# A change to a kernel

A Trainium2 kernel in raw Bass. Each change is traced through the code before it is run; then its result is given, and at the end why.

## The inputs

From the reference program:

~~~python
kernel_name = 'mk_vit_tower_d1_tok_img256_r4_5933b8'
~~~

The reference program's inputs, by name, type and shape:

~~~text
x: float32 [64, 1, 96, 96]
L0_tok_weight: float32 [1600, 64]
L0_tok_bias: float32 [64]
L0_attn_ln1_g: float32 [64]
L0_attn_ln1_b: float32 [64]
L0_attn_qkv_w: float32 [64, 192]
L0_attn_qkv_b: float32 [192]
L0_attn_bias_table: float32 [1023]
L0_attn_scale: float32 []
L0_attn_proj_w: float32 [64, 64]
L0_attn_proj_b: float32 [64]
L0_attn_ln2_g: float32 [64]
L0_attn_ln2_b: float32 [64]
L0_ffn_gate_w: float32 [64, 16]
L0_ffn_gate_b: float32 [16]
L0_ffn_w1: float32 [16, 64, 128]
L0_ffn_w2: float32 [16, 64, 128]
L0_ffn_w3: float32 [16, 128, 64]
~~~

## The kernel

This version passes the check below.

~~~python
from contextlib import ExitStack
import concourse.bass as bass
from concourse import mybir
ALU = mybir.AluOpType
ACT = mybir.ActivationFunctionType
F32 = mybir.dt.float32
F32R = mybir.dt.float32r
U32 = mybir.dt.uint32
AX_X = mybir.AxisListType.X
IMAGES, SIDE = 64, 96
PH, PW, STRIDE = 64, 25, 12
SEQ = (SIDE - PW) // STRIDE + 1
C = 64
COLS = STRIDE * (SEQ - 1) + PW
HCOLS = (COLS + 1) // 2
HSTEP = STRIDE // 2
TAPS = (PW + 1) // 2
TILE_IMAGES = 16
TOK = TILE_IMAGES * SEQ
TILES = IMAGES // TILE_IMAGES
CHUNK = 2
CHUNKS = TILES // CHUNK
CTOK = CHUNK * TOK
ALL = TILES * TOK
MASKED = -1.0e30
EXPERTS, HIDDEN, TOP = 16, 128, 2
GROUP = EXPERTS
EPS = 1e-5
FFN_COLS = 2 * GROUP * HIDDEN + GROUP * C
WARM = 9
FIRST_TAPS, FOLD_TAP = 5, 8
F = (2, 3, 5, 2)
KEEP, KEEP1 = 12, 2
PAIRS = EXPERTS // 2
LOW_ROW = 32
UPS = ([(0, p) for p in range(6)] + [(1, 0), (0, 6), (1, 1), (0, 7)] + [(1, p) for p in range(2, PAIRS)])
SMALL, SMALL_COLS = {}, 0
for _name, _rows, _n in (("tokb", 128, 1), ("ln1_b", C, 1), ("ln1_g", C, 1), ("scale", TOK, 1), ("qkv", C + 1, 3 * C),
                         ("proj", C + 1, C), ("ln2_g", C + 1, C), ("ln2_b", TOK, C), ("rel", TOK, SEQ),
                         ("gate_w", 128, EXPERTS), ("gate_b", 1, EXPERTS)):
    SMALL[_name] = (_rows, SMALL_COLS, _n)
    SMALL_COLS += _n
def vit_tower(nc, img_in, tokw_in, small_in, ffn_in, out):
    with ExitStack() as ctx:
        def sb(name, shape, dt=F32):
            return ctx.enter_context(nc.sbuf_tensor(name, shape, dt))
        def bank(name):
            return ctx.enter_context(nc.psum_tensor(name, [128, 512], F32))
        def two_banks(name):
            return ctx.enter_context(nc.psum_tensor(name, [128, 2, 512], F32))
        def sem(name):
            return ctx.enter_context(nc.semaphore(name))
        ps_up = [two_banks("ps_c"), two_banks("ps_a")]
        ps_c, ps_a = [[pair[:, c, :] for c in range(CHUNKS)] for pair in ps_up]
        ps_b = [bank(f"ps_b{c}") for c in range(CHUNKS)]
        ps_p = bank("ps_p")
        ps_d = bank("ps_d")
        ps_y = ps_d
        ps_o = [ps_p, ps_d]
        img = sb("img", [128, IMAGES, HCOLS])
        tokw = sb("tokw", [128, TAPS, C])
        small = sb("small", [128, SMALL_COLS])
        warm = sb("warm", [128, 512], mybir.dt.bfloat16)
        ident = sb("ident", [128, 128])
        fold2 = sb("fold2", [128, C])
        half_neg = sb("half_neg", [128, TILES])
        lnL = sb("lnL", [C + 1, C + 1])
        wT = sb("wT", [C, 3, C + 1])
        G = sb("G", [C + 1, C + 1])
        projm = sb("projm", [C + 1, 1])
        projX = sb("projX", [C + 1, 2 * C])
        VW = sb("VW", [C + 1, 2 * C])
        relmask = sb("relmask", [TOK, TOK])
        ones_row = sb("ones_row", [1, TOK])
        iota16 = sb("iota16", [TOK, EXPERTS])
        gT = sb("gT", [128, CHUNKS, TOK])
        h0b = sb("h0b", [TOK, TILES, C])
        y = sb("y", [TOK, TILES, C])
        yT = sb("yT", [C + 1, ALL])
        Z = sb("Z", [C + 1, ALL])
        V = sb("V", [TOK + 1, TILES, 2 * C])
        P = sb("P", [TOK, TILES, TOK + 1])
        PT = sb("PT", [TOK + 1, TILES, TOK])
        h1 = sb("h1", [TOK, TILES, C])
        x3 = sb("x3", [TOK, TILES, 2, C])
        xT = sb("xT", [128, ALL])
        stats = sb("stats", [TOK, 3, TILES, 6])
        mv = sb("mv", [TOK, 3, TILES, 2])
        ve = sb("ve", [TOK, 3, TILES])
        rstd = sb("rstd", [TOK, 3, TILES])
        nmax = sb("nmax", [TOK, TILES])
        eps_sum2 = sb("eps_sum2", [TOK, TILES])
        top8 = sb("top8", [TOK, TILES, 8])
        idx8 = sb("idx8", [TOK, TILES, 8], U32)
        gap = sb("gap", [TOK, TILES])
        tnh = sb("tnh", [TOK, TILES])
        wtop = sb("wtop", [TOK, TILES, TOP])
        hot = sb("hot", [TOK, TILES, TOP, EXPERTS])
        disp = sb("disp", [TOK, TILES, EXPERTS])
        dT = sb("dT", [LOW_ROW + EXPERTS, ALL], F32R)
        both = sb("both", [LOW_ROW + EXPERTS, PAIRS, 2, C], F32R)
        xd = sb("xd", [128, PAIRS, ALL])
        w12 = sb("w12", [128, 2, PAIRS, HIDDEN])
        w3 = sb("w3", [128, EXPERTS * C])
        sil = sb("sil", [HIDDEN, PAIRS, 2, ALL])
        hid = sb("hid", [HIDDEN, PAIRS, 2, ALL])
        ysum = sb("ysum", [128, ALL])
        res = sb("res", [TOK, TILES, C])
        def part(name):
            rows, c0, n = SMALL[name]
            return small[0:rows, c0:c0 + n]
        tokb, lnb, g1col, qkvR, projR, g2row, b2row, scale_c, rel_rows, gate_w, gate_row = (
            part(n) for n in ("tokb", "ln1_b", "ln1_g", "qkv", "proj", "ln2_g", "ln2_b", "scale", "rel",
                              "gate_w", "gate_b"))
        def up_weights(i, h, p):
            return w12[h * C:(h + 1) * C, i, p, :]
        def w3_of(e):
            return w3[:, e * C:(e + 1) * C]
        s_tokw, s_tokw2, s_small, s_out = sem("s_tokw"), sem("s_tokw2"), sem("s_small"), sem("s_out")
        s_img = [sem(f"s_img{t}") for t in range(TILES)]
        s_w, s_w3 = [sem("s_w1"), sem("s_w2")], sem("s_w3")
        warm_ready = sem("warm_ready")
        pool_const = sem("pool_const")
        ident_ready = sem("ident_ready")
        mask_ready = sem("mask_ready")
        half_ready = sem("half_ready")
        ones_ready = sem("ones_ready")
        fold_ready = sem("fold_ready")
        lnL_ready = sem("lnL_ready")
        projX_ready = sem("projX_ready")
        wT_psum, wT_ready = sem("wT_psum"), sem("wT_ready")
        GV_psum, GV_ready = sem("GV_psum"), sem("GV_ready")
        conv_done, gelu_done, h0_done = sem("conv_done"), sem("gelu_done"), sem("h0_done")
        ve_ready, rstd_ready = sem("ve_ready"), sem("rstd_ready")
        h0b_ready = sem("h0b_ready")
        y_ready, yT_psum, yT_ready = sem("y_ready"), sem("yT_psum"), sem("yT_ready")
        Z_psum, Z_ready, V_psum, V_ready = sem("Z_psum"), sem("Z_ready"), sem("V_psum"), sem("V_ready")
        score_done, max_ready, exp_done = sem("score_done"), sem("max_ready"), sem("exp_done")
        PT_psum, PT_ready = sem("PT_psum"), sem("PT_ready")
        attn_done, h1_ready, x3_ready = sem("attn_done"), sem("h1_ready"), sem("x3_ready")
        xT_psum, xT_ready = sem("xT_psum"), sem("xT_ready")
        logit_done, gap_ready, tanh_done = sem("logit_done"), sem("gap_ready"), sem("tanh_done")
        disp_ready, dT_psum, dT_high, dT_ready = sem("disp_ready"), sem("dT_psum"), sem("dT_high"), sem("dT_ready")
        both_ready, D_psum, xd_ready = sem("both_ready"), sem("D_psum"), sem("xd_ready")
        gates_up, silu_done = sem("gates_up"), sem("silu_done")
        values_up, hid_ready = sem("values_up"), sem("hid_ready")
        down_done, ysum_ready = sem("down_done"), sem("ysum_ready")
        res_psum, res_ready = sem("res_psum"), sem("res_ready")
        dve_step = sem("dve_step")
        pool_step = sem("pool_step")
        out_dst = out.rearrange("(t i) n d -> (i n) t d", t=TILES)
        block = ctx.enter_context(nc.Block())
        @block.sync
        def _(sp):
            sp.dma_start(tokw[:, 0:FIRST_TAPS, :], tokw_in[:, 0:FIRST_TAPS, :]).then_inc(s_tokw, 16)
            for t in range(TILES):
                b = slice(t * TILE_IMAGES, (t + 1) * TILE_IMAGES)
                sp.dma_start(img[:, b, :], img_in[t]).then_inc(s_img[t], 16)
                if t == CHUNK - 1:
                    sp.dma_start(tokw[:, FIRST_TAPS:TAPS, :], tokw_in[:, FIRST_TAPS:TAPS, :]).then_inc(s_tokw2, 16)
                    sp.dma_start(small[:], small_in).then_inc(s_small, 16)
            for i in range(2):
                for h in range(2):
                    rows, c0 = slice(h * C, (h + 1) * C), (i * EXPERTS + h * PAIRS) * HIDDEN
                    sp.dma_start(w12[rows, i, :, :],
                                 ffn_in[0, rows, c0:c0 + PAIRS * HIDDEN].rearrange("k (p h) -> k p h", p=PAIRS)
                                 ).then_inc(s_w[i], 16)
            sp.dma_start(w3[:], ffn_in[0, :, 2 * EXPERTS * HIDDEN:FFN_COLS]).then_inc(s_w3, 16)
            sp.wait_ge(res_ready, CHUNKS)
            sp.dma_start(out_dst, res[:]).then_inc(s_out, 16)
            sp.wait_ge(s_out, 16)
        @block.gpsimd
        def _(pool):
            n_step = [0]
            def link(ins):
                n_step[0] += 1
                ins.then_inc(pool_step, 1)
                pool.wait_ge(pool_step, n_step[0])
            nc.gpsimd.memset(half_neg[:], -0.5).then_inc(half_ready, 1)
            link(nc.gpsimd.memset(ident[:], 0.0))
            nc.gpsimd.affine_select(out=ident[:], in_=ident[:], compare_op=ALU.not_equal, fill=1.0, base=0,
                                    pattern=[[-1, 128]], channel_multiplier=1).then_inc(ident_ready, 1)
            nc.gpsimd.memset(ones_row[:], 1.0).then_inc(ones_ready, 1)
            pool.wait_ge(s_small, 16)
            rel_b = rel_rows.rearrange("p (a j) -> p a j", a=1).to_broadcast([TOK, TILE_IMAGES, SEQ])
            mask3 = relmask[:].rearrange("p (b j) -> p b j", j=SEQ)
            link(nc.gpsimd.affine_select(out=mask3, in_=rel_b, compare_op=ALU.is_ge, fill=MASKED, base=0,
                                         pattern=[[-SEQ, TILE_IMAGES], [0, SEQ]], channel_multiplier=1))
            nc.gpsimd.affine_select(out=mask3, in_=mask3, compare_op=ALU.is_ge, fill=MASKED, base=SEQ - 1,
                                    pattern=[[SEQ, TILE_IMAGES], [0, SEQ]], channel_multiplier=-1
                                    ).then_inc(mask_ready, 1)
            nc.gpsimd.iota(iota16[:], pattern=[[1, EXPERTS]], base=0, channel_multiplier=0,
                           allow_small_or_imprecise_dtypes=True).then_inc(pool_const, 1)
            def power(k, c, n):
                pool.wait_ge(ve_ready, n)
                t = slice(c * CHUNK, (c + 1) * CHUNK)
                nc.gpsimd.tensor_tensor(rstd[:, k, t], ve[:, k, t], half_neg[0:TOK, t],
                                        ALU.pow).then_inc(rstd_ready, 1)
            for n, (k, c) in enumerate(LN_ORDER):
                power(k, c, n + 1)
        @block.scalar
        def _(act):
            nc.scalar.preload_act_table(ACT.Gelu)
            act.wait_ge(s_small, 16)
            for c in range(CHUNKS):
                act.wait_ge(conv_done, c + 1)
                nc.scalar.activation(gT[:, c, :], ps_a[c][:, 0:TOK], ACT.Gelu, bias=tokb
                                     ).then_inc(gelu_done, 1)
            nc.scalar.preload_act_table(ACT.Exp)
            for c in range(CHUNKS):
                t0 = c * CHUNK
                act.wait_ge(max_ready, c + 1)
                for t in range(CHUNK):
                    nc.scalar.activation(P[:, t0 + t, 0:TOK], ps_c[c][0:TOK, t * TOK:(t + 1) * TOK], ACT.Exp,
                                         bias=nmax[:, t0 + t:t0 + t + 1],
                                         accum_out=P[:, t0 + t, TOK:TOK + 1]).then_inc(exp_done, 1)
                act.wait_ge(V_psum, c + 1)
                nc.scalar.copy(V[0:TOK, t0:t0 + CHUNK, :], ps_b[c][0:TOK, 0:CHUNK * 2 * C].rearrange(
                    "p (t n) -> p t n", t=CHUNK)).then_inc(V_ready, 1)
            nc.scalar.preload_act_table(ACT.Silu)
            for c in range(CHUNKS):
                act.wait_ge(xT_psum, c + 1)
                nc.scalar.copy(xT[:, c * CTOK:(c + 1) * CTOK], ps_b[c][:, 0:CTOK]).then_inc(xT_ready, 1)
            for p in range(PAIRS):
                act.wait_ge(gates_up, p + 1)
                nc.scalar.activation(sil[:, p, :, :], ps_up[slot_of(0, p)][:, :, 0:ALL], ACT.Silu
                                     ).then_inc(silu_done, 1)
                if p == 1:
                    act.wait_ge(gap_ready, 1)
                    nc.scalar.activation(tnh[:], gap[:], ACT.Tanh, scale=0.5).then_inc(tanh_done, 1)
                if p == 3:
                    act.wait_ge(dT_psum, 1)
                    act.wait_ge(both_ready, 3)
                    nc.scalar.copy(dT[0:EXPERTS, :], ps_p[0:EXPERTS, 0:ALL]).then_inc(dT_high, 1)
            act.wait_ge(down_done, 1)
            for c in range(CHUNKS):
                cols = slice(c * CTOK, (c + 1) * CTOK)
                nc.scalar.copy(ysum[:, cols], ps_y[:, cols]).then_inc(ysum_ready, 1)
        @block.vector
        def _(dve):
            n_step = [0]
            def step(*instructions):
                for ins in instructions:
                    n_step[0] += 1
                    ins.then_inc(dve_step, 1)
            def caught_up():
                dve.wait_ge(dve_step, n_step[0])
            def link(*instructions):
                step(*instructions)
                caught_up()
            nc.vector.memset(warm[:], 0.0).then_inc(warm_ready, 1)
            nc.vector.memset(lnL[C:C + 1, 0:C], 0.0).then_inc(lnL_ready, 1)
            nc.vector.memset(lnL[C:C + 1, C:C + 1], 1.0).then_inc(lnL_ready, 1)
            nc.vector.memset(yT[C:C + 1, :], 1.0).then_inc(lnL_ready, 1)
            dve.wait_ge(ident_ready, 1)
            nc.vector.tensor_tensor(fold2[:], ident[:, 0:C], ident[:, C:128], ALU.add).then_inc(fold_ready, 1)
            nc.vector.memset(dT[:].bitcast(F32), 0.0).then_inc(both_ready, 1)
            link(nc.vector.memset(both[:].bitcast(F32), 0.0))
            for r in (0, LOW_ROW):
                one_hot = ident[r:r + EXPERTS, r:r + EXPERTS].rearrange("k (h p a) -> k p h a", h=2, a=1)
                nc.vector.tensor_copy(both[r:r + EXPERTS, :, :, :], one_hot.to_broadcast([EXPERTS, PAIRS, 2, C])
                                      ).then_inc(both_ready, 1)
            dve.wait_ge(s_small, 16)
            nc.vector.tensor_copy(lnL[0:C, C:C + 1], lnb).then_inc(lnL_ready, 1)
            nc.vector.tensor_scalar(lnL[0:C, 0:C], ident[0:C, 0:C], g1col, None, ALU.mult
                                    ).then_inc(lnL_ready, 1)
            link(nc.vector.tensor_reduce(projm[:], projR, AX_X, ALU.add))
            link(nc.vector.tensor_scalar(projm[:], projm[:], 1.0 / C, None, ALU.mult))
            link(nc.vector.tensor_scalar(projX[:, 0:C], projR, projm[:, 0:1], None, ALU.subtract))
            nc.vector.tensor_tensor(projX[:, C:2 * C], projX[:, 0:C], g2row, ALU.mult).then_inc(projX_ready, 1)
            dve.wait_ge(wT_psum, 1)
            nc.vector.tensor_copy(wT[:], ps_p[0:C, 0:3 * (C + 1)].rearrange("p (i n) -> p i n", i=3)
                                  ).then_inc(wT_ready, 1)
            dve.wait_ge(GV_psum, 1)
            nc.vector.tensor_copy(G[:], ps_d[0:C + 1, 0:C + 1]).then_inc(GV_ready, 1)
            nc.vector.tensor_scalar(VW[:], ps_d[0:C + 1, 128:128 + 2 * C], scale_c[0:C + 1, :], None, ALU.mult
                                    ).then_inc(GV_ready, 1)
            nc.vector.tensor_copy(V[TOK:TOK + 1, :, :], projX[C:C + 1, :].rearrange("p (a n) -> p a n", a=1)
                                  .to_broadcast([1, TILES, 2 * C])).then_inc(GV_ready, 1)
            def bn(sources, k, c):
                t0 = c * CHUNK
                link(*[nc.vector.bn_stats(stats[:, k, t0 + t, :], sources[t]) for t in range(CHUNK)])
                link(*[nc.vector.bn_aggr(mv[:, k, t0 + t, :], stats[:, k, t0 + t, :]) for t in range(CHUNK)])
            def normal_stats(k, c, sources, mul, add):
                t0 = c * CHUNK
                bn(sources, k, c)
                nc.vector.tensor_scalar(ve[:, k, t0:t0 + CHUNK], mv[:, k, t0:t0 + CHUNK, 1], mul, add,
                                        ALU.mult, ALU.add).then_inc(ve_ready, 1)
            def h0_of(c):
                return [ps_a[c][0:TOK, 128 + t * C:128 + (t + 1) * C] for t in range(CHUNK)]
            def stats_in(c):
                dve.wait_ge(h0_done, c + 1)
                h0 = h0_of(c)
                normal_stats(0, c, h0, 1.0 + EPS, EPS * EPS)
                for t in range(CHUNK):
                    nc.vector.tensor_tensor(h0b[:, c * CHUNK + t, :], h0[t], b2row, ALU.add).then_inc(h0b_ready, 1)
            def norm_in(c):
                dve.wait_ge(rstd_ready, LN_ORDER.index((0, c)) + 1)
                for t in range(CHUNK):
                    g = c * CHUNK + t
                    nc.vector.tensor_scalar(y[:, g, :], h0_of(c)[t], mv[:, 0, g, 0:1], rstd[:, 0, g:g + 1],
                                            ALU.subtract, ALU.mult).then_inc(y_ready, 1)
            def copy_yT(c):
                dve.wait_ge(yT_psum, c + 1)
                nc.vector.tensor_copy(yT[0:C, c * CTOK:(c + 1) * CTOK], ps_a[c][0:C, 256:256 + CTOK]
                                      ).then_inc(yT_ready, 1)
            def copy_Z(c):
                dve.wait_ge(Z_psum, c + 1)
                nc.vector.tensor_copy(Z[:, c * CTOK:(c + 1) * CTOK], ps_a[c][0:C + 1, 0:CTOK]).then_inc(Z_ready, 1)
            def row_max(c):
                t0 = c * CHUNK
                dve.wait_ge(score_done, c + 1)
                nc.vector.tensor_reduce(nmax[:, t0:t0 + CHUNK],
                                        ps_c[c][0:TOK, 0:CTOK].rearrange("p (t m) -> p t m", t=CHUNK),
                                        AX_X, ALU.max, negate=True).then_inc(max_ready, 1)
            def square_sums(c):
                t = slice(c * CHUNK, (c + 1) * CHUNK)
                dve.wait_ge(exp_done, CHUNK * (c + 1))
                step(nc.vector.scalar_tensor_tensor(eps_sum2[:, t], P[:, t, TOK], EPS, P[:, t, TOK],
                                                    ALU.mult, ALU.mult))
            def copy_PT(c):
                t0 = c * CHUNK
                dve.wait_ge(PT_psum, c + 1)
                nc.vector.tensor_copy(PT[:, t0:t0 + CHUNK, :], ps_a[c][0:TOK + 1, 0:CTOK].rearrange(
                    "p (t m) -> p t m", t=CHUNK)).then_inc(PT_ready, 1)
            def attn_of(c):
                return [ps_o[c][0:TOK, t * 2 * C:t * 2 * C + 2 * C] for t in range(CHUNK)]
            def stats_out(c):
                dve.wait_ge(attn_done, c + 1)
                t0 = c * CHUNK
                bn([v[:, 0:C] for v in attn_of(c)], 1, c)
                nc.vector.tensor_tensor(ve[:, 1, t0:t0 + CHUNK], mv[:, 1, t0:t0 + CHUNK, 1],
                                        eps_sum2[:, t0:t0 + CHUNK], ALU.add).then_inc(ve_ready, 1)
            def residual(c):
                t0 = c * CHUNK
                dve.wait_ge(h0b_ready, CHUNK * (c + 1))
                dve.wait_ge(rstd_ready, LN_ORDER.index((1, c)) + 1)
                step(*[nc.vector.scalar_tensor_tensor(h1[:, t0 + t, :], attn_of(c)[t][:, C:2 * C],
                                                      rstd[:, 1, t0 + t:t0 + t + 1], h0b[:, t0 + t, :],
                                                      ALU.mult, ALU.add) for t in range(CHUNK)])
            def stats_x(c):
                t0 = c * CHUNK
                caught_up()
                normal_stats(2, c, [h1[:, t0 + t, :] for t in range(CHUNK)], 1.0, EPS)
            def norm_x(c):
                dve.wait_ge(rstd_ready, LN_ORDER.index((2, c)) + 1)
                for t in range(CHUNK):
                    g = c * CHUNK + t
                    nc.vector.tensor_scalar(x3[:, g, :, :], h1[:, g:g + 1, :].to_broadcast([TOK, 2, C]),
                                            mv[:, 2, g, 0:1], rstd[:, 2, g:g + 1], ALU.subtract, ALU.mult
                                            ).then_inc(x3_ready, 1)
            stats_in(0)
            norm_in(0)
            copy_yT(0)
            stats_in(1)
            copy_Z(0)
            norm_in(1)
            row_max(0)
            copy_yT(1)
            square_sums(0)
            copy_Z(1)
            copy_PT(0)
            row_max(1)
            stats_out(0)
            square_sums(1)
            copy_PT(1)
            residual(0)
            stats_out(1)
            stats_x(0)
            residual(1)
            stats_x(1)
            norm_x(0)
            norm_x(1)
            def weigh(p):
                dve.wait_ge(D_psum, p + 1)
                nc.vector.tensor_tensor(xd[:, p, :], ps_b[p % 2][:, 0:ALL], xT[:], ALU.mult).then_inc(xd_ready, 1)
            def hidden(p):
                dve.wait_ge(values_up, p + 1)
                dve.wait_ge(silu_done, p + 1)
                nc.vector.tensor_tensor(hid[:, p, :, :], ps_up[slot_of(1, p)][:, :, 0:ALL], sil[:, p, :, :], ALU.mult
                                        ).then_inc(hid_ready, 1)
            dve.wait_ge(logit_done, 1)
            lg = ps_p[0:TOK, 0:TILES * EXPERTS].rearrange("p (t e) -> p t e", t=TILES)
            link(*[nc.vector.max(top8[:, t, :], lg[:, t, :]) for t in range(TILES)])
            nc.vector.tensor_tensor(gap[:], top8[:, :, 0], top8[:, :, 1], ALU.subtract).then_inc(gap_ready, 1)
            link(*[nc.vector.max_index(idx8[:, t, :], top8[:, t, :], lg[:, t, :]) for t in range(TILES)])
            dve.wait_ge(pool_const, 1)
            step(*[nc.vector.tensor_tensor(
                hot[:, :, k, :],
                iota16[:].rearrange("p (a e) -> p a e", a=1).to_broadcast([TOK, TILES, EXPERTS]),
                idx8[:, :, k:k + 1].to_broadcast([TOK, TILES, EXPERTS]), ALU.is_equal) for k in range(TOP)])
            dve.wait_ge(tanh_done, 1)
            link(nc.vector.tensor_scalar(wtop[:, :, 0], tnh[:], 0.5, 0.5, ALU.mult, ALU.add),
                 nc.vector.tensor_scalar(wtop[:, :, 1], tnh[:], -0.5, 0.5, ALU.mult, ALU.add))
            link(*[nc.vector.tensor_tensor(hot[:, :, k, :], hot[:, :, k, :],
                                           wtop[:, :, k:k + 1].to_broadcast([TOK, TILES, EXPERTS]), ALU.mult)
                   for k in range(TOP)])
            nc.vector.tensor_tensor(disp[:], hot[:, :, 0, :], hot[:, :, 1, :], ALU.add).then_inc(disp_ready, 1)
            dve.wait_ge(dT_high, 1)
            nc.vector.tensor_tensor(dT[LOW_ROW:LOW_ROW + EXPERTS, :], ps_p[0:EXPERTS, 0:ALL],
                                    dT[0:EXPERTS, :].bitcast(F32), ALU.subtract).then_inc(dT_ready, 1)
            weigh(0)
            weigh(1)
            weigh(2)
            for p in range(PAIRS):
                hidden(p)
                if p + 3 < PAIRS:
                    weigh(p + 3)
            for c in range(CHUNKS):
                t0 = c * CHUNK
                dve.wait_ge(res_psum, c + 1)
                nc.vector.tensor_tensor(res[:, t0:t0 + CHUNK, :],
                                        ps_c[c][0:TOK, 0:CHUNK * C].rearrange("p (t d) -> p t d", t=CHUNK),
                                        h1[:, t0:t0 + CHUNK, :], ALU.add).then_inc(res_ready, 1)
        @block.tensor
        def _(pe):
            mm = nc.tensor.matmul
            def keep_clock(n, free_bank, columns=512):
                for _ in range(n):
                    mm(free_bank[:, 0:columns], warm[:, 0:128], warm[:, 0:columns], start=True, stop=True)
            pe.wait_ge(warm_ready, 1)
            keep_clock(WARM, ps_b[1])
            def fold_maps():
                pe.wait_ge(lnL_ready, 5)
                for i in range(3):
                    last = mm(ps_p[0:C, i * (C + 1):(i + 1) * (C + 1)], qkvR[:, i * C:(i + 1) * C], lnL[:],
                              start=True, stop=True)
                last.then_inc(wT_psum, 1)
            def join_maps():
                pe.wait_ge(wT_ready, 1)
                pe.wait_ge(projX_ready, 1)
                mm(ps_d[0:C + 1, 0:C + 1], wT[:, 0, :], wT[:, 1, :], start=True, stop=True)
                mm(ps_d[0:C + 1, 128:128 + 2 * C], wT[:, 2, :], projX[0:C, :], start=True, stop=True
                   ).then_inc(GV_psum, 1)
            def conv(c, taps):
                if taps[0] == 0:
                    for t in range(CHUNK):
                        pe.wait_ge(s_img[c * CHUNK + t], 16)
                for j in taps:
                    k = 128 if j < TAPS - 1 else C
                    for t in range(CHUNK):
                        b0 = (c * CHUNK + t) * TILE_IMAGES
                        patch = img[0:k, b0:b0 + TILE_IMAGES, j:j + HSTEP * (SEQ - 1) + 1:HSTEP]
                        last = mm(ps_a[c][t * C:(t + 1) * C, 0:TOK].rearrange("p (b n) -> p b n", n=SEQ),
                                  tokw[0:k, j, :], patch, start=(j == 0), stop=(j == TAPS - 1))
                if taps[-1] == TAPS - 1:
                    last.then_inc(conv_done, 1)
            def to_tokens(c):
                pe.wait_ge(gelu_done, c + 1)
                nc.tensor.transpose(ps_a[c][0:TOK, 128:256], gT[:, c, :], ident[:]).then_inc(h0_done, 1)
            def y_to_T(c):
                pe.wait_ge(y_ready, CHUNK * (c + 1))
                for t in range(CHUNK):
                    last = nc.tensor.transpose(ps_a[c][0:C, 256 + t * TOK:256 + (t + 1) * TOK],
                                               y[:, c * CHUNK + t, :], ident[0:TOK, 0:TOK])
                last.then_inc(yT_psum, 1)
            def project(c):
                cols = slice(c * CTOK, (c + 1) * CTOK)
                pe.wait_ge(yT_ready, c + 1)
                mm(ps_a[c][0:C + 1, 0:CTOK], G[:], yT[:, cols], start=True, stop=True).then_inc(Z_psum, 1)
            def values(c):
                for t in range(CHUNK):
                    tok = slice(c * CTOK + t * TOK, c * CTOK + (t + 1) * TOK)
                    last = mm(ps_b[c][0:TOK, t * 2 * C:(t + 1) * 2 * C], yT[:, tok], VW[:], start=True, stop=True)
                last.then_inc(V_psum, 1)
            def scores(c):
                pe.wait_ge(Z_ready, c + 1)
                for t in range(CHUNK):
                    tok = slice(c * CTOK + t * TOK, c * CTOK + (t + 1) * TOK)
                    last = mm(ps_c[c][0:TOK, t * TOK:(t + 1) * TOK], Z[:, tok], yT[:, tok],
                              start=False, stop=(t == CHUNK - 1), skip_group_check=True)
                last.then_inc(score_done, 1)
            def P_to_T(c):
                pe.wait_ge(exp_done, CHUNK * (c + 1))
                for t in range(CHUNK):
                    last = nc.tensor.transpose(ps_a[c][0:TOK + 1, t * TOK:(t + 1) * TOK], P[:, c * CHUNK + t, :],
                                               ident[0:TOK, 0:TOK])
                last.then_inc(PT_psum, 1)
            def attend(c):
                pe.wait_ge(PT_ready, c + 1)
                pe.wait_ge(V_ready, c + 1)
                for t in range(CHUNK):
                    last = mm(ps_o[c][0:TOK, t * 2 * C:(t + 1) * 2 * C], PT[:, c * CHUNK + t, :],
                              V[:, c * CHUNK + t, :], start=True, stop=True)
                last.then_inc(attn_done, 1)
            def x_to_T(c):
                pe.wait_ge(x3_ready, CHUNK * (c + 1))
                for t in range(CHUNK):
                    last = nc.tensor.transpose(ps_b[c][:, t * TOK:(t + 1) * TOK],
                                               x3[:, c * CHUNK + t, :, :].rearrange("p a d -> p (a d)"),
                                               ident[0:TOK, 0:TOK])
                last.then_inc(xT_psum, 1)
            pe.wait_ge(s_tokw, 16)
            conv(0, range(FIRST_TAPS))
            pe.wait_ge(s_tokw2, 16)
            conv(0, range(FIRST_TAPS, FOLD_TAP))
            fold_maps()
            conv(0, range(FOLD_TAP, TAPS))
            join_maps()
            conv(1, range(3))
            to_tokens(0)
            conv(1, range(3, TAPS))
            pe.wait_ge(GV_ready, 3)
            y_to_T(0)
            to_tokens(1)
            pe.wait_ge(mask_ready, 1)
            for c in range(CHUNKS):
                two = relmask[:].rearrange("p (a m) -> p a m", a=1).to_broadcast([TOK, CHUNK, TOK])
                mm(ps_c[c][0:TOK, 0:CTOK].rearrange("p (t m) -> p t m", t=CHUNK), ident[0:TOK, 0:TOK], two,
                   start=True, stop=False, skip_group_check=True)
            project(0)
            values(0)
            keep_clock(F[0], ps_d, 256)
            scores(0)
            keep_clock(F[1], ps_d, 256)
            y_to_T(1)
            keep_clock(F[2], ps_d, 256)
            project(1)
            P_to_T(0)
            keep_clock(F[3], ps_d, 256)
            scores(1)
            attend(0)
            values(1)
            P_to_T(1)
            attend(1)
            keep_clock(KEEP, ps_c[0])
            x_to_T(0)
            keep_clock(KEEP1, ps_c[0])
            x_to_T(1)
            def logits(c):
                if c == 0:
                    gate_b4 = gate_row.rearrange("p (a e) -> p a e", a=1).to_broadcast([1, TILES, EXPERTS])
                    mm(ps_p[0:TOK, 0:TILES * EXPERTS].rearrange("p (t e) -> p t e", t=TILES), ones_row[:], gate_b4,
                       start=True, stop=False, skip_group_check=True)
                for t in range(c * CHUNK, (c + 1) * CHUNK):
                    last = mm(ps_p[0:TOK, t * EXPERTS:(t + 1) * EXPERTS],
                              xT[0:C, t * TOK:(t + 1) * TOK], gate_w[0:C, :],
                              start=False, stop=(t == TILES - 1), skip_group_check=True)
                if c == CHUNKS - 1:
                    last.then_inc(logit_done, 1)
            def slot_free(i, p):
                k = UPS.index((i, p))
                if k >= 2:
                    was, q = UPS[k - 2]
                    pe.wait_ge(hid_ready if was else silu_done, q + 1)
            def up(i, p, cols=slice(0, ALL)):
                slot_free(i, p)
                if i == 1:
                    pe.wait_ge(xd_ready, p + 1)
                for h in range(2):
                    rows = slice(h * C, (h + 1) * C)
                    last = mm(ps_up[slot_of(i, p)][:, h, cols], up_weights(i, h, p),
                              xT[rows, cols] if i == 0 else xd[rows, p, cols], start=True, stop=True)
                if cols.stop == ALL:
                    last.then_inc(values_up if i else gates_up, 1)
            def down(p):
                pe.wait_ge(hid_ready, p + 1)
                for h in range(2):
                    last = mm(ps_y[h * C:(h + 1) * C, 0:ALL], w3_of(h * PAIRS + p), hid[:, p, h, :],
                              start=(p == 0), stop=(p == PAIRS - 1))
                if p == PAIRS - 1:
                    last.then_inc(down_done, 1)
            def dispatch_to_T():
                pe.wait_ge(disp_ready, 1)
                for t in range(TILES):
                    last = nc.tensor.transpose(ps_p[0:EXPERTS, t * TOK:(t + 1) * TOK], disp[:, t, :],
                                               ident[0:TOK, 0:TOK])
                last.then_inc(dT_psum, 1)
            def spread(p):
                pe.wait_ge(dT_ready, 1)
                if p >= 2:
                    pe.wait_ge(xd_ready, p - 1)
                mm(ps_b[p % 2][:, 0:ALL], both[:, p, :, :].rearrange("k h c -> k (h c)"), dT[:],
                   start=True, stop=True).then_inc(D_psum, 1)
            pe.wait_ge(ones_ready, 1)
            pe.wait_ge(s_w[0], 32)
            for c in range(CHUNKS):
                cols = slice(c * CTOK, (c + 1) * CTOK)
                pe.wait_ge(xT_ready, c + 1)
                logits(c)
                up(0, 0, cols)
            for p in range(1, 5):
                up(0, p)
            dispatch_to_T()
            up(0, 5)
            spread(0)
            spread(1)
            pe.wait_ge(s_w[1], 32)
            up(1, 0)
            spread(2)
            up(0, 6)
            spread(3)
            up(1, 1)
            up(0, 7)
            pe.wait_ge(s_w3, 16)
            for p in range(2, PAIRS, 2):
                for q in (p, p + 1):
                    if q + 2 < PAIRS:
                        spread(q + 2)
                    up(1, q)
                down(p - 2)
                down(p - 1)
            down(PAIRS - 2)
            down(PAIRS - 1)
            pe.wait_ge(fold_ready, 1)
            for c in range(CHUNKS):
                pe.wait_ge(ysum_ready, c + 1)
                for k in range(CHUNK):
                    t = c * CHUNK + k
                    last = mm(ps_c[c][0:TOK, k * C:(k + 1) * C], ysum[:, t * TOK:(t + 1) * TOK], fold2[:],
                              start=True, stop=True)
                last.then_inc(res_psum, 1)
def slot_of(i, p):
    return UPS.index((i, p)) % 2
LN_ORDER = [(0, 0), (0, 1), (1, 0), (1, 1), (2, 0), (2, 1)]
_OUT = (IMAGES, SEQ, C)
def kernel(**inputs):
    import numpy as np
    from concourse import bacc
    from concourse.bass_utils import run_bass_kernel_spmd
    a = {k.replace("L0_", ""): np.asarray(v) for k, v in inputs.items()}
    def by_parity(v):
        odd = np.concatenate([v[..., 1::2], np.zeros_like(v[..., :1])], axis=-1)
        return v[..., 0::2], odd
    rows = a["x"][:, 0, 0:PH, 0:COLS].reshape(TILES, TILE_IMAGES, PH, COLS).transpose(0, 2, 1, 3)
    img = np.concatenate(by_parity(rows), axis=1)
    taps = a["tok_weight"].reshape(PH, PW, C).transpose(0, 2, 1)
    tokw = np.concatenate(by_parity(taps), axis=0).transpose(0, 2, 1)
    table = a["attn_bias_table"]
    rel = np.stack([table[SEQ - 1 - i:2 * SEQ - 1 - i] for i in range(SEQ)])
    pieces = {
        "tokb": np.tile(a["tok_bias"], 2)[:, None],
        "ln1_b": a["attn_ln1_b"][:, None],
        "ln1_g": a["attn_ln1_g"][:, None],
        "scale": np.broadcast_to(a["attn_scale"], (TOK, 1)),
        "qkv": np.concatenate([a["attn_qkv_w"], a["attn_qkv_b"][None]]),
        "proj": np.concatenate([a["attn_proj_w"], a["attn_proj_b"][None]]),
        "ln2_g": np.broadcast_to(a["attn_ln2_g"], (C + 1, C)),
        "ln2_b": np.broadcast_to(a["attn_ln2_b"], (TOK, C)),
        "rel": np.tile(rel, (TILE_IMAGES, 1)),
        "gate_w": np.tile(a["ffn_gate_w"], (2, 1)),
        "gate_b": a["ffn_gate_b"][None],
    }
    small = np.zeros((128, SMALL_COLS), np.float32)
    for name, (n, c0, cols) in SMALL.items():
        small[0:n, c0:c0 + cols] = pieces[name]
    groups = EXPERTS // GROUP
    up = np.stack([a["ffn_w1"], a["ffn_w2"]]).reshape(2, groups, GROUP, C, HIDDEN).transpose(1, 3, 0, 2, 4)
    up = np.tile(up.reshape(groups, C, 2 * GROUP * HIDDEN), (1, 2, 1))
    down = a["ffn_w3"].reshape(groups, GROUP, HIDDEN, C).transpose(0, 2, 1, 3).reshape(groups, HIDDEN, GROUP * C)
    ffn = np.concatenate([up, down], axis=2)
    nc = bacc.Bacc("TRN2", target_bir_lowering=False, num_devices=1)
    arrays, args = {}, []
    for name, v in (("img", img), ("tokw", tokw), ("small", small), ("ffn", ffn)):
        arrays[f"in_{name}"] = np.ascontiguousarray(v)
        args.append(nc.dram_tensor(f"in_{name}", v.shape, F32, kind="ExternalInput").ap())
    args.append(nc.dram_tensor("out_dram", _OUT, F32, kind="ExternalOutput").ap())
    vit_tower(nc, *args)
    r = run_bass_kernel_spmd(nc, [arrays], core_ids=[0])
    return r.results[0]["out_dram"]
~~~

## The check

Each version is built for the chip and then run in the instruction-level simulator with its race detector on. The run must end, and the outputs must be finite and agree with the reference within bounds. A version can fail by a data race, a semaphore race, a deadlock, NaN or inf, wrong values, a read of memory that it has not written, or a refusal by the build. The simulator fills memory that was never written with NaN and refuses most reads of bytes that still belong to an earlier tile. The race detector takes semaphore waits and drains, with what follows from them, as order. Queue order serves between TensorE's matmuls and transposes, except in the row-tile case below; on another engine it does not order a compute instruction's write after an earlier compute instruction's read, whatever the distance. It also counts as data races, when nothing orders them, two engines on one PSUM bank and 32-partition quadrant, reads included; two matmuls from different row tiles of one tiling mode into one bank and quadrant; and two Pool instructions in which different Q7 cores both read or both write the same 16 partitions, the cores being counted from each operand's start partition. A wait on an engine's compute instruction covers its earlier compute instructions. Most reads of SBUF or PSUM bytes last written under another tensor's name are refused, padding included.

## Change 1, to the kernel above

~~~diff
--- before.py
+++ after.py
@@ -30,7 +30,8 @@
 WARM = 9
 FIRST_TAPS, FOLD_TAP = 5, 8
 F = (2, 3, 5, 2)
-KEEP, KEEP1 = 12, 2
+KEEP, KEEP1 = 7, 2
+OUTW = 2 * C + 1
 PAIRS = EXPERTS // 2
 LOW_ROW = 32
 UPS = ([(0, p) for p in range(6)] + [(1, 0), (0, 6), (1, 1), (0, 7)] + [(1, p) for p in range(2, PAIRS)])
@@ -70,6 +71,8 @@
         projm = sb("projm", [C + 1, 1])
         projX = sb("projX", [C + 1, 2 * C])
         VW = sb("VW", [C + 1, 2 * C])
+        pb_row = sb("pb_row", [C + 1, 2 * C])
+        eps_col = sb("eps_col", [128, 1])
         relmask = sb("relmask", [TOK, TOK])
         ones_row = sb("ones_row", [1, TOK])
         iota16 = sb("iota16", [TOK, EXPERTS])
@@ -78,9 +81,8 @@
         y = sb("y", [TOK, TILES, C])
         yT = sb("yT", [C + 1, ALL])
         Z = sb("Z", [C + 1, ALL])
-        V = sb("V", [TOK + 1, TILES, 2 * C])
-        P = sb("P", [TOK, TILES, TOK + 1])
-        PT = sb("PT", [TOK + 1, TILES, TOK])
+        V = sb("V", [TOK, TILES, OUTW])
+        PT = sb("PT", [TOK, TILES, TOK])
         h1 = sb("h1", [TOK, TILES, C])
         x3 = sb("x3", [TOK, TILES, 2, C])
         xT = sb("xT", [128, ALL])
@@ -90,6 +92,7 @@
         rstd = sb("rstd", [TOK, 3, TILES])
         nmax = sb("nmax", [TOK, TILES])
         eps_sum2 = sb("eps_sum2", [TOK, TILES])
+        lnv = sb("lnv", [TOK, 3, TILES])
         top8 = sb("top8", [TOK, TILES, 8])
         idx8 = sb("idx8", [TOK, TILES, 8], U32)
         gap = sb("gap", [TOK, TILES])
@@ -132,13 +135,14 @@
         GV_psum, GV_ready = sem("GV_psum"), sem("GV_ready")
         conv_done, gelu_done, h0_done = sem("conv_done"), sem("gelu_done"), sem("h0_done")
         ve_ready, rstd_ready = sem("ve_ready"), sem("rstd_ready")
+        eps_ready, ln_rstd_ready = sem("eps_ready"), sem("ln_rstd_ready")
         h0b_ready = sem("h0b_ready")
         y_ready, yT_psum, yT_ready = sem("y_ready"), sem("yT_psum"), sem("yT_ready")
         Z_psum, Z_ready, V_psum, V_ready = sem("Z_psum"), sem("Z_ready"), sem("V_psum"), sem("V_ready")
-        score_done, max_ready, exp_done = sem("score_done"), sem("max_ready"), sem("exp_done")
-        PT_psum, PT_ready = sem("PT_psum"), sem("PT_ready")
+        score_done, max_ready, shifted, exp_done = sem("score_done"), sem("max_ready"), sem("shifted"), sem("exp_done")
+        var_ready, lnv_step = sem("var_ready"), sem("lnv_step")
         attn_done, h1_ready, x3_ready = sem("attn_done"), sem("h1_ready"), sem("x3_ready")
-        xT_psum, xT_ready = sem("xT_psum"), sem("xT_ready")
+        xT_psum, xT_ready, xT_second = sem("xT_psum"), sem("xT_ready"), sem("xT_second")
         logit_done, gap_ready, tanh_done = sem("logit_done"), sem("gap_ready"), sem("tanh_done")
         disp_ready, dT_psum, dT_high, dT_ready = sem("disp_ready"), sem("dT_psum"), sem("dT_high"), sem("dT_ready")
         both_ready, D_psum, xd_ready = sem("both_ready"), sem("D_psum"), sem("xd_ready")
@@ -181,6 +185,8 @@
             nc.gpsimd.affine_select(out=ident[:], in_=ident[:], compare_op=ALU.not_equal, fill=1.0, base=0,
                                     pattern=[[-1, 128]], channel_multiplier=1).then_inc(ident_ready, 1)
             nc.gpsimd.memset(ones_row[:], 1.0).then_inc(ones_ready, 1)
+            nc.gpsimd.memset(eps_col[:], EPS).then_inc(eps_ready, 1)
+            nc.gpsimd.memset(V[:, :, 2 * C:OUTW], 1.0).then_inc(eps_ready, 1)
             pool.wait_ge(s_small, 16)
             rel_b = rel_rows.rearrange("p (a j) -> p a j", a=1).to_broadcast([TOK, TILE_IMAGES, SEQ])
             mask3 = relmask[:].rearrange("p (b j) -> p b j", j=SEQ)
@@ -206,21 +212,50 @@
                 act.wait_ge(conv_done, c + 1)
                 nc.scalar.activation(gT[:, c, :], ps_a[c][:, 0:TOK], ACT.Gelu, bias=tokb
                                      ).then_inc(gelu_done, 1)
-            nc.scalar.preload_act_table(ACT.Exp)
-            for c in range(CHUNKS):
-                t0 = c * CHUNK
-                act.wait_ge(max_ready, c + 1)
-                for t in range(CHUNK):
-                    nc.scalar.activation(P[:, t0 + t, 0:TOK], ps_c[c][0:TOK, t * TOK:(t + 1) * TOK], ACT.Exp,
-                                         bias=nmax[:, t0 + t:t0 + t + 1],
-                                         accum_out=P[:, t0 + t, TOK:TOK + 1]).then_inc(exp_done, 1)
+            nc.scalar.preload_act_table_set("natural_log_exp_and_others")
+            def softmax(c):
+                t0 = c * CHUNK
+                act.wait_ge(shifted, c + 1)
+                nc.scalar.activation(PT[:, t0:t0 + CHUNK, :], ps_a[c][0:TOK, 0:CTOK].rearrange(
+                    "p (t m) -> p t m", t=CHUNK), ACT.Exp).then_inc(exp_done, 1)
+            def copy_V(c):
                 act.wait_ge(V_psum, c + 1)
-                nc.scalar.copy(V[0:TOK, t0:t0 + CHUNK, :], ps_b[c][0:TOK, 0:CHUNK * 2 * C].rearrange(
+                nc.scalar.copy(V[:, c * CHUNK:(c + 1) * CHUNK, 0:2 * C], ps_b[c][0:TOK, 0:CHUNK * 2 * C].rearrange(
                     "p (t n) -> p t n", t=CHUNK)).then_inc(V_ready, 1)
+            n_ln = [0]
+            def ln_linked():
+                act.wait_ge(lnv_step, n_ln[0])
+            def square_sums(c):
+                t0 = c * CHUNK
+                act.wait_ge(attn_done, c + 1)
+                sums = ps_o[c][0:TOK, 0:CHUNK * OUTW].rearrange("p (t n) -> p t n", t=CHUNK)[:, :, 2 * C]
+                n_ln[0] += 1
+                nc.scalar.activation(eps_sum2[:, t0:t0 + CHUNK], sums, ACT.Square, scale=EPS ** 0.5
+                                     ).then_inc(lnv_step, 1)
+            def rstd_of(k, c, bias):
+                t0 = c * CHUNK
+                act.wait_ge(var_ready, LN_LATE.index((k, c)) + 1)
+                ln_linked()
+                for t in range(t0, t0 + CHUNK):
+                    n_ln[0] += 1
+                    nc.scalar.activation(lnv[:, k, t:t + 1], mv[:, k, t, 1:2], ACT.Ln, bias=bias(t)
+                                         ).then_inc(lnv_step, 1)
+                ln_linked()
+                nc.scalar.activation(rstd[:, k, t0:t0 + CHUNK], lnv[:, k, t0:t0 + CHUNK], ACT.Exp, scale=-0.5
+                                     ).then_inc(ln_rstd_ready, 1)
+            copy_V(0)
+            softmax(0)
+            copy_V(1)
+            softmax(1)
+            act.wait_ge(eps_ready, 2)
+            for c in range(CHUNKS):
+                square_sums(c)
+                rstd_of(1, c, lambda t: eps_sum2[:, t:t + 1])
+            for c in range(CHUNKS):
+                rstd_of(2, c, lambda t: eps_col[0:TOK, :])
             nc.scalar.preload_act_table(ACT.Silu)
-            for c in range(CHUNKS):
-                act.wait_ge(xT_psum, c + 1)
-                nc.scalar.copy(xT[:, c * CTOK:(c + 1) * CTOK], ps_b[c][:, 0:CTOK]).then_inc(xT_ready, 1)
+            act.wait_ge(xT_psum, 1)
+            nc.scalar.copy(xT[:, 0:CTOK], ps_b[0][:, 0:CTOK]).then_inc(xT_ready, 1)
             for p in range(PAIRS):
                 act.wait_ge(gates_up, p + 1)
                 nc.scalar.activation(sil[:, p, :, :], ps_up[slot_of(0, p)][:, :, 0:ALL], ACT.Silu
@@ -251,6 +286,7 @@
             nc.vector.memset(warm[:], 0.0).then_inc(warm_ready, 1)
             nc.vector.memset(lnL[C:C + 1, 0:C], 0.0).then_inc(lnL_ready, 1)
             nc.vector.memset(lnL[C:C + 1, C:C + 1], 1.0).then_inc(lnL_ready, 1)
+            nc.vector.memset(pb_row[0:C, :], 0.0)
             nc.vector.memset(yT[C:C + 1, :], 1.0).then_inc(lnL_ready, 1)
             dve.wait_ge(ident_ready, 1)
             nc.vector.tensor_tensor(fold2[:], ident[:, 0:C], ident[:, C:128], ALU.add).then_inc(fold_ready, 1)
@@ -268,22 +304,22 @@
             link(nc.vector.tensor_scalar(projm[:], projm[:], 1.0 / C, None, ALU.mult))
             link(nc.vector.tensor_scalar(projX[:, 0:C], projR, projm[:, 0:1], None, ALU.subtract))
             nc.vector.tensor_tensor(projX[:, C:2 * C], projX[:, 0:C], g2row, ALU.mult).then_inc(projX_ready, 1)
+            dve.wait_ge(projX_ready, 1)
+            link(nc.vector.tensor_copy(pb_row[C:C + 1, :], projX[C:C + 1, :]))
             dve.wait_ge(wT_psum, 1)
             nc.vector.tensor_copy(wT[:], ps_p[0:C, 0:3 * (C + 1)].rearrange("p (i n) -> p i n", i=3)
                                   ).then_inc(wT_ready, 1)
             dve.wait_ge(GV_psum, 1)
             nc.vector.tensor_copy(G[:], ps_d[0:C + 1, 0:C + 1]).then_inc(GV_ready, 1)
-            nc.vector.tensor_scalar(VW[:], ps_d[0:C + 1, 128:128 + 2 * C], scale_c[0:C + 1, :], None, ALU.mult
-                                    ).then_inc(GV_ready, 1)
-            nc.vector.tensor_copy(V[TOK:TOK + 1, :, :], projX[C:C + 1, :].rearrange("p (a n) -> p a n", a=1)
-                                  .to_broadcast([1, TILES, 2 * C])).then_inc(GV_ready, 1)
+            nc.vector.scalar_tensor_tensor(VW[:], ps_d[0:C + 1, 128:128 + 2 * C], scale_c[0:C + 1, :], pb_row[:],
+                                           ALU.mult, ALU.add).then_inc(GV_ready, 1)
             def bn(sources, k, c):
                 t0 = c * CHUNK
                 link(*[nc.vector.bn_stats(stats[:, k, t0 + t, :], sources[t]) for t in range(CHUNK)])
-                link(*[nc.vector.bn_aggr(mv[:, k, t0 + t, :], stats[:, k, t0 + t, :]) for t in range(CHUNK)])
+                return [nc.vector.bn_aggr(mv[:, k, t0 + t, :], stats[:, k, t0 + t, :]) for t in range(CHUNK)]
             def normal_stats(k, c, sources, mul, add):
                 t0 = c * CHUNK
-                bn(sources, k, c)
+                link(*bn(sources, k, c))
                 nc.vector.tensor_scalar(ve[:, k, t0:t0 + CHUNK], mv[:, k, t0:t0 + CHUNK, 1], mul, add,
                                         ALU.mult, ALU.add).then_inc(ve_ready, 1)
             def h0_of(c):
@@ -313,37 +349,24 @@
                 nc.vector.tensor_reduce(nmax[:, t0:t0 + CHUNK],
                                         ps_c[c][0:TOK, 0:CTOK].rearrange("p (t m) -> p t m", t=CHUNK),
                                         AX_X, ALU.max, negate=True).then_inc(max_ready, 1)
-            def square_sums(c):
-                t = slice(c * CHUNK, (c + 1) * CHUNK)
-                dve.wait_ge(exp_done, CHUNK * (c + 1))
-                step(nc.vector.scalar_tensor_tensor(eps_sum2[:, t], P[:, t, TOK], EPS, P[:, t, TOK],
-                                                    ALU.mult, ALU.mult))
-            def copy_PT(c):
-                t0 = c * CHUNK
-                dve.wait_ge(PT_psum, c + 1)
-                nc.vector.tensor_copy(PT[:, t0:t0 + CHUNK, :], ps_a[c][0:TOK + 1, 0:CTOK].rearrange(
-                    "p (t m) -> p t m", t=CHUNK)).then_inc(PT_ready, 1)
             def attn_of(c):
-                return [ps_o[c][0:TOK, t * 2 * C:t * 2 * C + 2 * C] for t in range(CHUNK)]
+                return [ps_o[c][0:TOK, t * OUTW:t * OUTW + 2 * C] for t in range(CHUNK)]
             def stats_out(c):
                 dve.wait_ge(attn_done, c + 1)
-                t0 = c * CHUNK
-                bn([v[:, 0:C] for v in attn_of(c)], 1, c)
-                nc.vector.tensor_tensor(ve[:, 1, t0:t0 + CHUNK], mv[:, 1, t0:t0 + CHUNK, 1],
-                                        eps_sum2[:, t0:t0 + CHUNK], ALU.add).then_inc(ve_ready, 1)
+                bn([v[:, 0:C] for v in attn_of(c)], 1, c)[-1].then_inc(var_ready, 1)
             def residual(c):
                 t0 = c * CHUNK
                 dve.wait_ge(h0b_ready, CHUNK * (c + 1))
-                dve.wait_ge(rstd_ready, LN_ORDER.index((1, c)) + 1)
+                dve.wait_ge(ln_rstd_ready, LN_LATE.index((1, c)) + 1)
                 step(*[nc.vector.scalar_tensor_tensor(h1[:, t0 + t, :], attn_of(c)[t][:, C:2 * C],
                                                       rstd[:, 1, t0 + t:t0 + t + 1], h0b[:, t0 + t, :],
                                                       ALU.mult, ALU.add) for t in range(CHUNK)])
             def stats_x(c):
                 t0 = c * CHUNK
                 caught_up()
-                normal_stats(2, c, [h1[:, t0 + t, :] for t in range(CHUNK)], 1.0, EPS)
+                bn([h1[:, t0 + t, :] for t in range(CHUNK)], 2, c)[-1].then_inc(var_ready, 1)
             def norm_x(c):
-                dve.wait_ge(rstd_ready, LN_ORDER.index((2, c)) + 1)
+                dve.wait_ge(ln_rstd_ready, LN_LATE.index((2, c)) + 1)
                 for t in range(CHUNK):
                     g = c * CHUNK + t
                     nc.vector.tensor_scalar(x3[:, g, :, :], h1[:, g:g + 1, :].to_broadcast([TOK, 2, C]),
@@ -357,13 +380,9 @@
             norm_in(1)
             row_max(0)
             copy_yT(1)
-            square_sums(0)
             copy_Z(1)
-            copy_PT(0)
             row_max(1)
             stats_out(0)
-            square_sums(1)
-            copy_PT(1)
             residual(0)
             stats_out(1)
             stats_x(0)
@@ -371,6 +390,8 @@
             stats_x(1)
             norm_x(0)
             norm_x(1)
+            dve.wait_ge(xT_psum, 2)
+            nc.vector.tensor_copy(xT[:, CTOK:ALL], ps_b[1][:, 0:CTOK]).then_inc(xT_second, 1)
             def weigh(p):
                 dve.wait_ge(D_psum, p + 1)
                 nc.vector.tensor_tensor(xd[:, p, :], ps_b[p % 2][:, 0:ALL], xT[:], ALU.mult).then_inc(xd_ready, 1)
@@ -470,17 +491,27 @@
                     last = mm(ps_c[c][0:TOK, t * TOK:(t + 1) * TOK], Z[:, tok], yT[:, tok],
                               start=False, stop=(t == CHUNK - 1), skip_group_check=True)
                 last.then_inc(score_done, 1)
-            def P_to_T(c):
-                pe.wait_ge(exp_done, CHUNK * (c + 1))
-                for t in range(CHUNK):
-                    last = nc.tensor.transpose(ps_a[c][0:TOK + 1, t * TOK:(t + 1) * TOK], P[:, c * CHUNK + t, :],
-                                               ident[0:TOK, 0:TOK])
-                last.then_inc(PT_psum, 1)
+                two = ident[0:TOK, 0:TOK].rearrange("p (a m) -> p a m", a=1).to_broadcast([TOK, CHUNK, TOK])
+                mm(ps_a[c][0:TOK, 0:CTOK].rearrange("p (t m) -> p t m", t=CHUNK), relmask[:], two,
+                   start=True, stop=False, skip_group_check=True)
+                for t in range(CHUNK):
+                    tok = slice(c * CTOK + t * TOK, c * CTOK + (t + 1) * TOK)
+                    mm(ps_a[c][0:TOK, t * TOK:(t + 1) * TOK], yT[:, tok], Z[:, tok],
+                       start=False, stop=False, skip_group_check=True)
+            def subtract_max(c):
+                pe.wait_ge(max_ready, c + 1)
+                for t in range(CHUNK):
+                    g = c * CHUNK + t
+                    last = mm(ps_a[c][0:TOK, t * TOK:(t + 1) * TOK],
+                              nmax[:, g:g + 1].to_broadcast([TOK, TOK]), ident[0:TOK, 0:TOK],
+                              start=False, stop=(t == CHUNK - 1), skip_group_check=True)
+                last.then_inc(shifted, 1)
             def attend(c):
-                pe.wait_ge(PT_ready, c + 1)
+                pe.wait_ge(exp_done, c + 1)
                 pe.wait_ge(V_ready, c + 1)
-                for t in range(CHUNK):
-                    last = mm(ps_o[c][0:TOK, t * 2 * C:(t + 1) * 2 * C], PT[:, c * CHUNK + t, :],
+                pe.wait_ge(eps_ready, 2)
+                for t in range(CHUNK):
+                    last = mm(ps_o[c][0:TOK, t * OUTW:(t + 1) * OUTW], PT[:, c * CHUNK + t, :],
                               V[:, c * CHUNK + t, :], start=True, stop=True)
                 last.then_inc(attn_done, 1)
             def x_to_T(c):
@@ -500,7 +531,7 @@
             conv(1, range(3))
             to_tokens(0)
             conv(1, range(3, TAPS))
-            pe.wait_ge(GV_ready, 3)
+            pe.wait_ge(GV_ready, 2)
             y_to_T(0)
             to_tokens(1)
             pe.wait_ge(mask_ready, 1)
@@ -514,14 +545,14 @@
             scores(0)
             keep_clock(F[1], ps_d, 256)
             y_to_T(1)
+            subtract_max(0)
             keep_clock(F[2], ps_d, 256)
             project(1)
-            P_to_T(0)
+            attend(0)
             keep_clock(F[3], ps_d, 256)
             scores(1)
-            attend(0)
             values(1)
-            P_to_T(1)
+            subtract_max(1)
             attend(1)
             keep_clock(KEEP, ps_c[0])
             x_to_T(0)
@@ -576,7 +607,7 @@
             pe.wait_ge(s_w[0], 32)
             for c in range(CHUNKS):
                 cols = slice(c * CTOK, (c + 1) * CTOK)
-                pe.wait_ge(xT_ready, c + 1)
+                pe.wait_ge(xT_second if c else xT_ready, 1)
                 logits(c)
                 up(0, 0, cols)
             for p in range(1, 5):
@@ -612,7 +643,8 @@
                 last.then_inc(res_psum, 1)
 def slot_of(i, p):
     return UPS.index((i, p)) % 2
-LN_ORDER = [(0, 0), (0, 1), (1, 0), (1, 1), (2, 0), (2, 1)]
+LN_ORDER = [(0, 0), (0, 1)]
+LN_LATE = [(1, 0), (1, 1), (2, 0), (2, 1)]
 _OUT = (IMAGES, SEQ, C)
 def kernel(**inputs):
     import numpy as np
~~~

### Trace

**Step 1. The hunks in order.** SEQ=6, TOK=96, TILES=4, CTOK=192, ALL=384, C=64, OUTW=129.
- Constants: KEEP becomes 7 and OUTW is new.
- SBUF: new `pb_row` [65,128], `eps_col` [128,1] and `lnv` [96,3,4]. V becomes [96,4,129], PT becomes [96,4,96], and P is removed.
- Semaphores: new `eps_ready`, `ln_rstd_ready`, `shifted`, `var_ready`, `lnv_step`, `xT_second`. PT_psum and PT_ready are removed.
- Pool: memsets of `eps_col` and of column 128 of V.
- ACT: a new table set. `softmax` reads ps_a. `copy_V`, `square_sums` (reads ps_o) and `rstd_of` (Ln, then Exp) are new or moved. The xT copy covers only c=0.
- DVE: `pb_row` is built and folded into VW. `bn` returns the bn_aggr list. `square_sums` and `copy_PT` go. `stats_out` and `stats_x` increment var_ready. The second xT copy moves here.
- PE: `scores` also builds transposed scores in ps_a. `subtract_max` replaces `P_to_T`. `attend` writes 129 columns per tile. GV_ready is awaited at 2.
- LN_ORDER shrinks to two entries and LN_LATE has four.

**Step 2. Transposed scores.** ps_c[q,m] holds Z[:,q]·yT[:,m] + relmask[q,m]. In ps_a, `relmask[:]` is stationary and the identity is moving, so out[m,q] = relmask[q,m]. Then `yT[:, tok], Z[:, tok]` adds the same product transposed. The max term has lhsT[k,m] = nmax[k] against the identity, which gives nmax[q] in column q. The algebra agrees. Masked entries stay near -1e30, and Exp gives 0.

Does any start=True land in the ps_a[c] bank between `scores(c)` and `subtract_max(c)`? For c=0 the PE issues keep_clock on ps_d and then y_to_T(1) on ps_a[1]. For c=1 it issues values(1) on ps_b[1]. Neither touches the open bank. The Trainium skill's PSUM page says that first_mm clears bits over one bank and the written quadrants only, so the partial sums survive.

**Step 3. Old readers of ps_a.** The relmask matmul overwrites columns 0:192, where Z and part of h0 lay. `pe.wait_ge(Z_ready, c + 1)` follows copy_Z(c), and norm_in and copy_yT precede it in the chain. The later `up(0,1)` writes ps_a. ACT's read there is covered by attend's `pe.wait_ge(exp_done, c + 1)`.

**Step 4. Bias and sum.** The old row 96 of V times the row sum gave sum·projX[C]. Now VW row 64 gains projX[C] after scaling, and yT row 64 is 1, so every V row carries the bias. The result is the same. Column 128 of V is 1.0, so output column 128 is the sum. Two tiles occupy 258 columns, within 512.

pb_row rows 0:64 come from a memset with no increment. The later `link(nc.vector.memset(both...` wait covers it. Row 64 is linked, and its projX source is ordered by `dve.wait_ge(projX_ready, 1)`. `scalar_tensor_tensor` has one PSUM tensor input. Its SBUF input starts at partition 0.

**Step 5. GV_ready.** The increments are G and VW, two in all, and the PE awaits 2. The third increment belonged to the removed V row write. The count agrees.

**Step 6. V and eps_col writes.** Pool writes column 128 while ACT writes columns 0:128, which are disjoint bytes. `attend` waits `eps_ready, 2` and V_ready. ACT waits `eps_ready, 2` before the Ln that uses eps_col. The Pool operands all start at partition 0, so each partition group belongs to the same core.

**Step 7. Deadlock walk.** PE order: scores(0), y_to_T(1), subtract_max(0), project(1), attend(0), scores(1), values(1), subtract_max(1), attend(1).
- subtract_max(0) needs max_ready 1, from row_max(0), which needs score_done 1 only.
- attend(0) needs ACT copy_V(0) and softmax(0), supplied by values(0) and shifted 1.
- scores(1) needs Z_ready 2. copy_Z(1) follows project(1).
- subtract_max(1) needs row_max(1), which needs score_done 2.
- DVE residual(0) awaits ln_rstd_ready 1. ACT reaches it after softmax(1) and var_ready 1, and var_ready 1 comes from stats_out(0), before residual(0).
- var_ready then runs stats_out(1)=2, stats_x(0)=3, stats_x(1)=4, the same order as LN_LATE. residual(1) needs ln_rstd_ready 2, which needs only attn_done 2 and var_ready 2.

No cycle appears.

**Step 8. ACT chain.** lnv_step after square_sums(0) is 1. rstd_of(1,0) waits 1, raises it to 3, waits 3, and then issues Exp. square_sums(1) makes 4, and rstd_of(1,1) ends at 6. (2,0) ends at 8 and (2,1) at 10. Each read of eps_sum2 and lnv follows a completion wait. Value: exp(-0.5·ln(var + EPS·sum²)) is the required rstd.

**Step 9. Engines sharing ps_o.** `ps_o = [ps_p, ps_d]`. DVE `stats_out(c)` waits `attn_done, c + 1` and issues bn_stats on ps_o[c][0:96, ...]. ACT `square_sums(c)` waits the same `attn_done, c + 1` and reads `ps_o[c][0:TOK, ...][:, :, 2 * C]`. Is anything else between the two reads?

For c=0, ACT's earlier waits are V_psum 2, shifted 2 and eps_ready 2. shifted 2 comes through max_ready 2 from row_max(1), which DVE issues before stats_out(0). That orders row_max(1) before Square, but not bn_stats. `var_ready` is incremented after bn_stats, yet ACT waits on it only in `rstd_of`, after Square has been issued. In the other direction, DVE has no wait on lnv_step, and its first wait on ACT's late work is in `residual(0)`, after stats_out(0). The two reads of ps_p in quadrants 0 to 2 are unordered.

**Step 10. The same for c=1.** After the Exp of rstd_of(1,0), ACT issues square_sums(1) on ps_d once attn_done is 2. DVE passes ln_rstd_ready 1, runs the two residual(0) operations on ps_p, then bn_stats on ps_d. ln_rstd_ready 1 precedes Square(1), so it does not cover it. Nothing links Square(1) with bn_stats(1), and they can run close together.

Different columns do not help. The skill's PSUM page states that ScalarE and VectorE reads of one bank and quadrant collide even on disjoint columns. The check counts reads too.

**Step 11. Remaining places.** residual(c) against Square(c) on ps_o[c] is ordered by ln_rstd_ready. ACT reads xT from ps_b[0] and DVE from ps_b[1], which are separate banks. The PE awaits xT_ready and xT_second before logits and spread, and weigh follows through D_psum. What `preload_act_table_set` does in the builder is not printed.

**Step 12. Weighing.** Values, counts and waits appear sound elsewhere. The unordered pair is ACT's Square against DVE's bn_stats on one PSUM bank, for both chunks and on every schedule. The race detector is expected to report it, on ps_p or ps_d.

Verdict before the run: it fails with a data race (chance of passing: 7 in 100).

### Result

The version failed with a data race.

~~~text
PsumBankConflict: PSUM bank conflict (core 0): Activation READ(ps_p) and the earlier DVE READ(ps_p) both use PSUM bank 6, partitions 0-31, and nothing orders them: the earlier instruction is DVE instruction #46 and engine Activation is only synchronized with DVE instructions through #44.
Prior Instruction I-236 : DVE BNStats out=[dt.float32@stats_set+30:[[72, 96], [1, 6]]] in=[dt.float32@ps_p_set+129:[[512, 96], [1, 64]]]  update:S[dve_step]++1
Current Instruction I-110 : ACT Activation wait:S[attn_done]>=1 out=[dt.float32@eps_sum2_set:[[4, 96], [1, 2]]] in=[dt.float32@ps_p_set+128:[[512, 96], [129, 2]], 0, 0.0031622776601683794, 0] func=ActivationFunctionType.Square  update:S[lnv_step]++1
~~~

## Trying a fix

Steps 9 and 10 found this fault: the message's Activation Square and DVE instruction #46, BNStats, both read `ps_p`, bank 6, with ACT synchronized only through #44. Both chunks need Square ordered after `bn_stats`; `var_ready` supplies that, and includes `attn_done`.

~~~diff
--- before.py
+++ after.py
@@ -228,5 +228,5 @@
             def square_sums(c):
                 t0 = c * CHUNK
-                act.wait_ge(attn_done, c + 1)
+                act.wait_ge(var_ready, LN_LATE.index((1, c)) + 1)
                 sums = ps_o[c][0:TOK, 0:CHUNK * OUTW].rearrange("p (t n) -> p t n", t=CHUNK)[:, :, 2 * C]
                 n_ln[0] += 1
~~~

`var_ready` reaches 1 and 2 only after the matching `bn_stats`, so Square follows on both banks, and `residual(c)` still follows Square through `ln_rstd_ready`. The new wait for 2 needs `residual(0)`, which needs only the Exp already issued before `square_sums(1)`, so no cycle appears. The main risk is a second fault that the stopped run hid, in later banks or in values; none is visible in the printed waits. Chance of passing: 85 in 100.

The patched version passed the check.

The pass confirms that no ordering fault remains at either bank and that nothing deadlocks; the patched version was not run on a chip. It cures the fault and gives up the overlap of Square with `bn_stats` and `bn_aggr`; `square_sums(1)` now also follows `residual(0)`, which DVE issues before `stats_out(1)`. The forecast's "which needs only the Exp already issued" is false: `residual(0)` also waits for `h0b_ready` 2, and `stats_out(1)` waits for `attn_done` 2. No cycle follows.

## Why change 1 failed

The deciding rule, in the check's text and on the Trainium skill's PSUM page, is that two engines may not touch one bank and quadrant unordered, reads and disjoint columns included.

Before the change only DVE read the attention output in `ps_o[c]`: ACT put the row sums into `P` in SBUF through `accum_out`.

A chip would be harmed whenever the reads overlap: the page measured ScalarE-read with VectorE-read as raising `PSUM_COLLISION`, mostly with wrong data. This kernel was not run on a chip.

The trace in hindsight. The trace's forecast was right, and steps 9 and 10 decided it. Step 7 is false in "which needs score_done 1 only": `row_max(0)` also queues behind DVE waits for `h0_done` 2, `Z_psum` 1 and `rstd_ready` 2. The PE work behind these is issued before `subtract_max(0)`, so its finding of no cycle stands. Step 10's pair on `ps_d` is not named by the message; the code bears it out, and the patched line orders it too. Step 11 left `preload_act_table_set` open; the patched version keeps that line and passes, so the build and simulator accept it.

To carry over. When a change makes an engine read a PSUM bank and quadrant that another engine already accesses, check that the two engines' accesses are ordered. A shared producer semaphore does not order the two reads against each other, and disjoint columns do not help.
